# A change to a kernel

A Trainium2 kernel in raw Bass. Each change is traced through the code before it is run; then its result is given, and at the end why.

## The inputs

From the reference program:

~~~python
kernel_name = 'mk_perceiver_d1_seqx_r4_887c45'
~~~

The reference program's inputs, by name, type and shape:

~~~text
x: float32 [16, 64, 1024]
ctx_1024: float32 [16, 1601, 256]
mask_SxS2_ff0: float32 [64, 1601]
L0_attn_w_gate: float32 [2752, 1024]
L0_attn_w_up: float32 [2752, 1024]
L0_attn_w_down: float32 [1024, 2752]
L0_ffn_router_w: float32 [8, 1024]
L0_ffn_router_b: float32 [8]
L0_ffn_A: float32 [8, 16, 1024]
L0_ffn_Bm: float32 [8, 1024, 16]
~~~

## The kernel

This version passes the check below. Parts that the changes do not touch are left out, as marked.

~~~python
from contextlib import ExitStack
import numpy as np
import concourse.bass as bass
import concourse.mybir as mybir
F32 = mybir.dt.float32
F32R = mybir.dt.float32r
BF16 = mybir.dt.bfloat16
I32 = mybir.dt.int32
ALU = mybir.AluOpType
ACT = mybir.ActivationFunctionType
AX = mybir.AxisListType
B, S, D = 16, 64, 1024
T, HD = 1601, 32
NH, NG = 32, 8
I = 2752
# ... lines 16 to 18 left out
P = 128
# ... lines 20 to 25 left out
TC = (T + P - 1) // P
TLAST = T - (TC - 1) * P
HALF_G = NG // 2
# ... lines 29 to 31 left out
IC = (I + P - 1) // P
ILAST = I - (IC - 1) * P
# ... lines 34 to 45 left out
    def sb(name, shape, dt):
        return ctx.enter_context(nc.sbuf_tensor(f"{phase}_{name}", shape, dt))
    def ps(name, shape):
        return ctx.enter_context(nc.psum_tensor(f"{phase}_{name}", shape, F32))
    def sem(name):
        sems.append(nc.alloc_semaphore(f"{phase}_{name}"))
        return sems[-1]
    return sb, ps, sem
class LayerNorm:
    def __init__(self, nc, ctx, name):
        sem = places(nc, ctx, name)[2]
# ... lines 57 to 64 left out
    def vector(self, dve, x, out, n, gain, out_ready):
# ... lines 66 to 71 left out
        dve.tensor_scalar(self.mv[:, 1:2], self.mv[:, 1:2], EPS, None, ALU.add).then_inc(self.var_ready, 1)
# ... lines 73 to 81 left out
def query_stacks(nc, x, ctx_nat, qstack, q_norms, k_norms):
    with ExitStack() as ctx:
        sb, ps, sem = places(nc, ctx, "queries")
        xt = sb("xt", [P, 2, D], F32)
        q = sb("q", [P, 2, D], F32)
        q3 = sb("q3", [P, 2, NH, 3, HD], F32)
        stack = sb("stack", [3 * HD, 2, 2, NH, S], F32R)
        eye = sb("eye", [P, P], F32)
        BLK = NH // 4
        bank = [ps(f"qT{i}", [P, 512]) for i in range(BLK)]
        ln = LayerNorm(nc, ctx, "ln1")
        KSLOTS = 4
        kn = sb("kn", [P, KSLOTS, TC, NG, HD], F32)
# ... lines 95 to 151 left out
        def _(dve):
            dve.memset(k_norms[:, :, :, :], 0.0).then_inc(k_cleared, 1)
            dve.wait_ge(k_cleared, 1)
            def sum_keys(b):
                dve.wait_ge(k_squared, b + 1)
                dve.tensor_reduce(k_norms[:, b, 0:TC - 1, :], kn[:, b % KSLOTS, 0:TC - 1], AX.X, ALU.add)
                dve.tensor_reduce(k_norms[0:TLAST, b, TC - 1, :], kn[0:TLAST, b % KSLOTS, TC - 1], AX.X, ALU.add
                                  ).then_inc(k_summed, 1)
            def queries(t):
# ... lines 161 to 164 left out
                ln.vector(dve, xt[:, j, :], q[:, j, :], t, HD ** -0.5, q_ready)
# ... lines 166 to 168 left out
                for r in range(3):
                    last = dve.tensor_copy(q3[:, j, :, r, :], q[:, j, :].rearrange("p (h d) -> p h d", d=HD))
# ... lines 171 to 174 left out
                dve.tensor_reduce(q_norms[:, t * NH:(t + 1) * NH], q[:, j, :].rearrange("p (h d) -> p h d", d=HD),
                                  AX.X, ALU.add).then_inc(normed, 1)
            queries(0)
            for t in range(TILES):
                if t + 1 < TILES:
                    queries(t + 1)
                for n in range(BLK):
                    dve.wait_ge(hi_done, t * BLK + n + 1)
                    lo = stack[2 * HD:, t % 2, :, 4 * n:4 * n + 4, :]
                    src = bank[n][2 * HD:3 * HD, :].rearrange("p (h b s) -> p b h s", b=2, s=S)
# ... lines 185 to 193 left out
        def _(act):
            ln.scalar(act, 0)
            for t in range(TILES):
# ... lines 197 to 201 left out
                for n in range(BLK):
                    act.wait_ge(turned, t * BLK + n + 1)
                    src = bank[n][0:3 * HD, :].rearrange("p (h b s) -> p b h s", b=2, s=S)
                    for b in range(2):
                        last = act.copy(stack[:, j, b, 4 * n:4 * n + 4, :], src[:, b])
                    last.then_inc(hi_done, 1)
        @block.tensor
        def _(pe):
            pe.wait_ge(eye_ready, 2)
            for t in range(TILES):
                pe.wait_ge(q3_ready, t + 1)
                for n in range(BLK):
                    if t >= 1:
                        pe.wait_ge(lo_done, (t - 1) * BLK + n + 1)
                    for k in range(4):
                        last = pe.transpose(bank[n][0:3 * HD, k * P:(k + 1) * P],
                                            q3[:, t % 2, 4 * n + k].rearrange("p r d -> p (r d)"), eye[:, :])
                    last.then_inc(turned, 1)
def attention(nc, x, ctx_nat, ctx_t, mask, qstack, shifts, x1):
    with ExitStack() as ctx:
        sb, ps, sem = places(nc, ctx, "attn")
        SPLIT = 3 * HD
        ROWS = SPLIT + 2
        TE = T + T % 2
        kraw = sb("kraw", [P, 2, T], F32)
        khi = sb("khi", [P, T], F32R)
        klo = sb("klo", [P, T], F32R)
        kstack = sb("kstack", [ROWS, 2, HALF_G, TE], F32R)
        qs = sb("qs", [ROWS, 2, HALF_Q], F32R)
        vraw = sb("vraw", [P, 2, TC, HALF_G * HD], F32)
        vaug = sb("vaug", [P, 2, TC, HALF_G, HD + 1], F32)
# ... lines 233 to 239 left out
        probs = sb("probs", [P, 2, 512], F32)
        o_sb = sb("o_sb", [HD + 1, 2, 256], F32)
# ... lines 242 to 245 left out
        ones = sb("ones", [P, T], F32)
        row_scores = ps("row_scores", [P, 2048])
        scores = ps("scores", [P, 2, 512])
        o_acc = ps("o_acc", [P, 512])
# ... lines 250 to 256 left out
        kraw_full = [sem(f"kraw_full{u}") for u in range(2)]
        vraw_full = [sem(f"vraw_full{u}") for u in range(2)]
        stack_full = [[sem(f"stack_full{u}{p}") for p in range(2)] for u in range(2)]
# ... lines 260 to 262 left out
        khi_done = sem("khi_done")
# ... lines 264 to 271 left out
        exp_done = sem("exp_done")
        pv_done = sem("pv_done")
# ... lines 274 to 281 left out
        STACK = 7 * 16
        MAX_AT = {2 * m: m for m in range(8)}
        SHIFT_AT, TURN_AT = 17, 15
        rows = lambda c: P if c < TC - 1 else TLAST
        start_at_one = (x_added, pv_done, x1_stored, o_turned, exp_done, o_copied, o_normed)
        block = ctx.enter_context(nc.Block())
        def load_kraw(sp, b, u):
            sp.dma_start(kraw[:, u, :], ctx_t[bass.ds(b * 2 + u, 1)].rearrange("o p t -> (o p) t")
                         ).then_inc(kraw_full[u], 16)
        def load_vraw(sp, b, u):
            v = ctx_nat[bass.ds(b, 1), :, u * P:(u + 1) * P]
            sp.dma_start(vraw[:, u, 0:TC - 1, :],
                         v[:, 0:(TC - 1) * P].rearrange("o (c p) d -> p (o c) d", p=P)).then_inc(vraw_full[u], 16)
            sp.dma_start(vraw[0:TLAST, u, TC - 1, :],
                         v[:, (TC - 1) * P:T].rearrange("o p d -> (o p) d")).then_inc(vraw_full[u], 16)
        def load_stack(sp, b, u, p):
            for g in (2 * p, 2 * p + 1):
                for r, part in enumerate((khi, klo, khi)):
                    sp.dma_start(kstack[r * HD:(r + 1) * HD, u, g, 0:T].bitcast(F32),
                                 part[g * HD:(g + 1) * HD, :].bitcast(F32)).then_inc(stack_full[u][p], 16)
            cols = slice(p * 512, (p + 1) * 512)
            sp.dma_start(qs[0:SPLIT, u, cols].bitcast(F32),
                         qstack[bass.ds(b, 1), :, u * HALF_Q + p * 512:u * HALF_Q + (p + 1) * 512]
                         .rearrange("o p n -> (o p) n")).then_inc(stack_full[u][p], 16)
# ... lines 306 to 312 left out
        def _(sp):
# ... lines 314 to 320 left out
            for u in range(2):
                sp.wait_ge(khi_done, u + 1)
# ... lines 323 to 326 left out
            def unit(b, u, last):
# ... lines 328 to 336 left out
                if not last:
                    sp.wait_ge(khi_done, n + 3)
                    sp.wait_ge(klo_done, n + 3)
                    sp.wait_ge(pv_done, n * STEPS + TC + 1)
# ... lines 341 to 343 left out
                if not last:
                    sp.wait_ge(pv_done, n * STEPS + STEPS + 1)
# ... lines 346 to 356 left out
        def _(pool):
            identity(pool, eye[:, :], eye_ready)
            pool.memset(pickf[:, :], 0.0).then_inc(const_ready, 1)
            pool.memset(ones[:, :], 1.0).then_inc(const_ready, 1)
# ... lines 361 to 367 left out
            def split_low(n, u):
                pool.wait_ge(khi_done, n + 1)
                pool.tensor_tensor(klo[:, :], kraw[:, u, :], khi[:, :].bitcast(F32),
                                   ALU.subtract).then_inc(klo_done, 1)
            def augment(n, b, u):
                pool.wait_ge(vraw_full[u], (b + 1) * 32)
                pool.sem_inc(past_wait[2])
                vr = vraw[:, u].rearrange("p c (g d) -> p c g d", d=HD)
                for c in range(TC - 1):
                    pool.tensor_copy(vaug[:, u, c, :, 0:HD], vr[:, c])
                pool.tensor_copy(vaug[0:TLAST, u, TC - 1, :, 0:HD], vr[0:TLAST, TC - 1]).then_inc(vaug_done, 1)
            split_low(0, 0)
            augment(0, 0, 0)
            for p in range(2):
                pool.wait_ge(stack_full[0][p], STACK)
            split_low(1, 1)
            def unit(b, u, last):
                n = b * 2 + u
                if not (last and u == 1):
                    b_next = b if u == 0 else b + 1
                    pool.wait_ge(pv_done, n * STEPS + 1)
                    augment(n + 1, b_next, 1 - u)
                if not last:
                    for p in range(2):
                        pool.wait_ge(stack_full[1 - u][p], (b_next + 1) * STACK)
                    split_low(n + 2, u)
# ... lines 394 to 399 left out
        def _(dve):
# ... lines 401 to 404 left out
            for u in range(2):
                for g in range(HALF_G):
                    dve.tensor_copy(kstack[SPLIT:ROWS, u, g, 0:T], ones[SPLIT:ROWS, :]).then_inc(mask_hi, 1)
                dve.tensor_copy(kstack[:, u, :, T:TE], ones[0:ROWS, 0:HALF_G * (TE - T)].unsqueeze(2)).then_inc(mask_hi, 1)
# ... lines 409 to 412 left out
            def round_keys(n, b, u):
                dve.wait_ge(kraw_full[u], (b + 1) * 16)
                dve.tensor_copy(khi[:, :], kraw[:, u, :]).then_inc(khi_done, 1)
            def row_max(n, m):
# ... lines 417 to 420 left out
                dve.tensor_tensor_reduce(junk[:, :], row_scores[:, 0:T], mask2[:, :], 1.0, -FMAX,
                                         ALU.add, ALU.max, maxima[:, m:m + 1]).then_inc(max_done, 1)
# ... lines 423 to 429 left out
            def normalise(n, b, u, p):
                m = n * 2 + p
                o = misc[:, 0:4 * (HD + 1)].rearrange("p (q d) -> p q d", d=HD + 1)
# ... lines 433 to 435 left out
                dve.reciprocal(rden[:, :], o[:, :, HD]).then_inc(rden_ready, 1)
                dve.wait_ge(rden_ready, m + 1)
                out = xo[:, :].rearrange("s (q h d) -> s h q d", h=2, d=HD)
                q0 = 8 * u + 4 * p
                for h in range(2):
                    half = slice(h * S, (h + 1) * S)
                    last = dve.tensor_tensor(out[:, h, q0:q0 + 4, :], o[half, :, 0:HD],
                                             rden[half, :].unsqueeze(2).broadcast_to([S, 4, HD]), ALU.mult)
                last.then_inc(o_normed, 1)
                if u == 1 and p == 1:
                    dve.wait_ge(o_normed, m + 2)
                    dve.wait_ge(xr_full, (b + 1) * 16)
                    dve.tensor_tensor(xo[:, :], xo[:, :], xr[:, :], ALU.add).then_inc(x_added, 1)
            round_keys(0, 0, 0)
            for p in range(2):
                dve.wait_ge(stack_full[0][p], STACK)
            round_keys(1, 0, 1)
# ... lines 453 to 455 left out
            def unit(b, u, last):
# ... lines 457 to 459 left out
                if more:
                    for m in range(8):
                        row_max(n + 1, m)
                        if m == 1 and not last:
                            for p in range(2):
                                dve.wait_ge(stack_full[1 - u][p], (b_next + 1) * STACK)
                            round_keys(n + 2, b + 1, u)
# ... lines 467 to 476 left out
        def _(act):
            def unit(b, u):
                n = b * 2 + u
                for k in range(STEPS):
                    c = k % TC
                    act.wait_ge(scores_ready, n * STEPS + k + 1)
                    if k >= 2:
                        act.wait_ge(pv_done, n * STEPS + k)
                    else:
                        act.wait_ge(pv_done, n * STEPS + 1)
                    act.activation(probs[0:rows(c), k % 2, :], scores[0:rows(c), k % 2, :],
                                   ACT.Exp).then_inc(exp_done, 1)
                    if c == TC - 1:
                        p = k // TC
                        act.wait_ge(pv_done, n * STEPS + k + 2)
                        act.wait_ge(o_turned, n * 2 + p + 1)
                        for j in range(2):
                            last = act.copy(o_sb[:, j, :], o_acc[j * 64:j * 64 + HD + 1, 0:256])
# ... lines 495 to 499 left out
        def _(pe):
# ... lines 501 to 503 left out
            def max_tile(n, b, u, m):
                if m % 4 == 0:
                    pe.wait_ge(stack_full[u][m // 4], (b + 1) * STACK)
# ... lines 507 to 518 left out
            def score(n, b, u, k):
                p, c = k // TC, k % TC
                if k >= 2:
                    pe.wait_ge(exp_done, n * STEPS + k)
                else:
                    pe.wait_ge(exp_done, n * STEPS + 1)
                if k == 0:
                    pe.wait_ge(shift_full[u], (b + 1) * 16)
                t = slice(c * P, c * P + rows(c))
                out = scores[0:rows(c), k % 2, :]
# ... lines 529 to 534 left out
            def weigh(n, u, k):
                p, c = k // TC, k % TC
                pe.wait_ge(exp_done, n * STEPS + k + 2)
# ... lines 538 to 541 left out
                for j in range(2):
                    last = pe.matmul(o_acc[j * 64:j * 64 + HD + 1, 0:256], vaug[0:rows(c), u, c, 2 * p + j, :],
                                     probs[0:rows(c), k % 2, j * 256:(j + 1) * 256],
                                     start=(c == 0), stop=(c == TC - 1))
                last.then_inc(pv_done, 1)
            def turn_output(n, p, maxima_turned):
# ... lines 548 to 551 left out
                for j in range(2):
                    for h in range(2):
                        at = (2 * j + h) * (HD + 1)
                        last = pe.transpose(misc[:, at:at + HD + 1], o_sb[:, j, h * P:(h + 1) * P],
                                            eye[0:HD + 1, 0:HD + 1])
                last.then_inc(o_turned, 1)
            for m in range(8):
                max_tile(0, 0, 0, m)
            turn_maxima(0, 0)
            def unit(b, u, last):
                n = b * 2 + u
                more = not (last and u == 1)
                b_next = b if u == 0 else b + 1
                score(n, b, u, 0)
                for k in range(STEPS):
                    if k + 1 < STEPS:
                        score(n, b, u, k + 1)
                    weigh(n, u, k)
                    if more and k in MAX_AT:
                        max_tile(n + 1, b_next, 1 - u, MAX_AT[k])
                    if k == TURN_AT:
                        turn_output(n, 0, n + 1)
                    if more and k == SHIFT_AT:
                        turn_maxima(n + 1, n * 2 + 1)
                turn_output(n, 1, n + 2 if more else n + 1)
            with pe.Fori(0, B - 1) as b:
                for u in range(2):
                    unit(b, u, False)
            for u in range(2):
                unit(B - 1, u, True)
def score_bound(nc, q_norms, k_norms, mask, bound, bounded):
    with ExitStack() as ctx:
        sb, ps, sem = places(nc, ctx, "bound")
        mk = sb("mk", [P, T], F32)
        most = sb("most", [P, 3], F32)
        all_most = sb("all_most", [P, 3], F32)
        low = sb("low", [P, 1], F32)
        prod = sb("prod", [P, 1], F32)
        ok = sb("ok", [P, 2], F32)
        mk_full = sem("mk_full")
        step = sem("step")
        reduced = sem("reduced")
        prod_ready = sem("prod_ready")
        bound_ready = sem("bound_ready")
        block = ctx.enter_context(nc.Block())
        @block.sync
        def _(sp):
            sp.dma_start(mk[0:S, :], mask).then_inc(mk_full, 16)
        @block.scalar
        def _(act):
            act.wait_ge(prod_ready, 1)
            act.activation(bound, prod[:, :], ACT.Sqrt).then_inc(bound_ready, 1)
        @block.vector
        def _(dve):
            dve.memset(most[:, :], 0.0).then_inc(step, 1)
            dve.wait_ge(step, 1)
            dve.wait_ge(mk_full, 16)
            dve.tensor_reduce(most[:, 1:2], k_norms[:, :, :, :].rearrange("p b c g -> p (b c g)"), AX.X,
                              ALU.max).then_inc(step, 1)
            dve.tensor_reduce(most[:, 0:1], q_norms, AX.X, ALU.max).then_inc(step, 1)
            dve.tensor_reduce(low[0:S, :], mk[0:S, :], AX.X, ALU.max).then_inc(step, 1)
            dve.wait_ge(step, 4)
            dve.scalar_tensor_tensor(most[0:S, 2:3], low[0:S, :], -1.0, low[0:S, :], ALU.mult,
                                     ALU.max).then_inc(step, 1)
            dve.wait_ge(reduced, 1)
            dve.tensor_tensor(prod[:, :], all_most[:, 0:1], all_most[:, 1:2], ALU.mult).then_inc(step, 1)
            dve.tensor_scalar(ok[:, 0:1], all_most[:, 2:3], MASK_MOST, None, ALU.is_le).then_inc(step, 1)
            dve.wait_ge(step, 7)
            dve.scalar_tensor_tensor(bounded, prod[:, :], BOUND_MOST ** 2, ok[:, 0:1], ALU.is_le,
                                     ALU.mult).then_inc(step, 1)
            dve.tensor_scalar(prod[:, :], prod[:, :], 1.001, None, ALU.mult).then_inc(prod_ready, 1)
            dve.wait_ge(bound_ready, 1)
        @block.gpsimd
        def _(pool):
            pool.wait_ge(step, 5)
            pool.partition_all_reduce(all_most[:, :], most[:, :], P, bass.bass_isa.ReduceOp.max).then_inc(reduced, 1)
def attention_bounded(nc, x, ctx_nat, ctx_t, mask, bound, qstack, x1):
    with ExitStack() as ctx:
        sb, ps, sem = places(nc, ctx, "fast")
        SPLIT = 3 * HD
        SLOTS = 2
        RING = 4
        AHEAD = 2
# ... lines 635 to 640 stand in the diff
        kstack = sb("kstack", [SPLIT, 2, HALF_G, T], F32R)
        qs = sb("qs", [SPLIT, 2, HALF_Q], F32R)
        vraw = sb("vraw", [P, 2, TC, HALF_G * HD], F32)
        mask_s = sb("mask_s", [S, T], F32)
        row_most = sb("row_most", [S, 1], F32)
# ... lines 646 to 651 stand in the diff
        xr = sb("xr", [S, D], F32)
        xo = sb("xo", [S, D], F32)
        eye = sb("eye", [P, P], F32)
        scores = ps("scores", [P, SLOTS, WIDE])
        o_acc = ps("o_acc", [P, 2, 512])
        misc = ps("misc", [P, 512])
        ones_ready = sem("ones_ready")
        eye_ready = sem("eye_ready")
        mask_full = sem("mask_full")
        mask_step = sem("mask_step")
        mask_turned = sem("mask_turned")
        mask_copied = sem("mask_copied")
        kraw_full = [sem(f"kraw_full{u}") for u in range(2)]
        vraw_full = [sem(f"vraw_full{u}") for u in range(2)]
        stack_full = [sem(f"stack_full{u}") for u in range(2)]
        xr_full = sem("xr_full")
        khi_done = sem("khi_done")
        klo_done = sem("klo_done")
        scores_ready = sem("scores_ready")
# ... lines 671 to 676 stand in the diff
        o_normed = sem("o_normed")
        x_added = sem("x_added")
        x1_stored = sem("x1_stored")
# ... lines 680 to 686 stand in the diff
            with eng.Fori(1, UNITS // LAP - 1) as lap:
                for j in range(LAP):
                    unit(lap * LAP + j, lap * (LAP // 2) + j // 2, j, looped=True)
            for n in range(UNITS - LAP, UNITS):
                unit(n, n // 2, n % LAP)
        block = ctx.enter_context(nc.Block())
        def load_kraw(sp, b, u):
            sp.dma_start(kraw[:, u, :], ctx_t[bass.ds(b * 2 + u, 1)].rearrange("o p t -> (o p) t")
                         ).then_inc(kraw_full[u], 16)
        def load_vraw(sp, b, u):
            v = ctx_nat[bass.ds(b, 1), :, u * P:(u + 1) * P]
            sp.dma_start(vraw[:, u, 0:TC - 1, :],
                         v[:, 0:(TC - 1) * P].rearrange("o (c p) d -> p (o c) d", p=P)).then_inc(vraw_full[u], 16)
            sp.dma_start(vraw[0:TLAST, u, TC - 1, :],
                         v[:, (TC - 1) * P:T].rearrange("o p d -> (o p) d")).then_inc(vraw_full[u], 16)
        def load_stack(sp, b, u):
            for g in range(HALF_G):
                for r, part in enumerate((khi, klo, khi)):
                    sp.dma_start(kstack[r * HD:(r + 1) * HD, u, g, :].bitcast(F32),
                                 part[g * HD:(g + 1) * HD, :].bitcast(F32)).then_inc(stack_full[u], 16)
            sp.dma_start(qs[0:SPLIT, u, :].bitcast(F32),
                         qstack[bass.ds(b, 1), :, u * HALF_Q:(u + 1) * HALF_Q]
                         .rearrange("o p n -> (o p) n")).then_inc(stack_full[u], 16)
        @block.sync
        def _(sp):
            sp.dma_start(mask_s[:, :], mask).then_inc(mask_full, 16)
            for u in range(2):
                load_kraw(sp, 0, u)
                load_vraw(sp, 0, u)
            for u in range(2):
                sp.wait_ge(khi_done, u + 1)
                sp.wait_ge(klo_done, u + 1)
                load_stack(sp, 0, u)
                if u == 0:
                    load_kraw(sp, 1, 0)
            def store(b):
                sp.wait_ge(x_added, b + 1)
                sp.dma_start(x1[bass.ds(b * S, S), :], xo[:, :]).then_inc(x1_stored, 16)
            def unit(n, b, j, looped=False):
                u = j % 2
                more = looped or n + 2 < UNITS
                if looped or n + 3 < UNITS:
                    sp.wait_ge(klo_done, n + 2)
                    load_kraw(sp, b + 1 if u == 0 else b + 2, 1 - u)
                if u == 0:
                    if looped or n > 0:
                        store(b - 1)
                    sp.dma_start(xr[:, :], x[bass.ds(b * S, S), :]).then_inc(xr_full, 16)
                if more:
                    sp.wait_ge(khi_done, n + 3)
                    sp.wait_ge(klo_done, n + 3)
                    sp.wait_ge(scores_ready, n * TC + TC)
                    load_stack(sp, b + 1, u)
                    sp.wait_ge(pv_done, n * TC + TC)
                    load_vraw(sp, b + 1, u)
            over_units(sp, unit)
            store(B - 1)
            sp.wait_ge(x1_stored, 16 * B)
        @block.gpsimd
        def _(pool):
            identity(pool, eye[:, :], eye_ready)
            pool.memset(ones[:, :], 1.0).then_inc(ones_ready, 1)
            def split_low(n, u):
                pool.wait_ge(khi_done, n + 1)
                pool.tensor_tensor(klo[:, :], kraw[:, u, :], khi[:, :].bitcast(F32),
                                   ALU.subtract).then_inc(klo_done, 1)
            split_low(0, 0)
            pool.wait_ge(stack_full[0], STACK)
# ... lines 755 to 763 stand in the diff
            dve.wait_ge(mask_full, 16)
            dve.tensor_reduce(row_most[:, :], mask_s[:, :], AX.X, ALU.max).then_inc(mask_step, 1)
# ... lines 766 to 777 stand in the diff
                for c in range(c0, c1):
                    last = dve.tensor_copy(mask_t[0:rows(c), c, :], misc[0:rows(c), (c - c0) * S:(c - c0 + 1) * S])
                last.then_inc(mask_copied, 1)
            dve.wait_ge(mask_copied, 4)
            def add_mask(n, j, k, looped):
                g = n * TC + k
                at = j * TC + k
                dve.wait_ge(scores_ready, g + 1)
                if looped or g >= SLOTS:
                    dve.wait_ge(exp_done, g + 1 - SLOTS)
                m = mask_t[0:rows(k), k, :].unsqueeze(1).broadcast_to([rows(k), WIDE // S, S])
                dve.tensor_tensor(masked[0:rows(k), at % SLOTS, :].rearrange("p (h s) -> p h s", s=S),
                                  scores[0:rows(k), at % SLOTS, :].rearrange("p (h s) -> p h s", s=S), m,
                                  ALU.add).then_inc(mask_added, 1)
            def normalise(n, b, u):
                turned = misc[:, :].rearrange("p (w q g d) -> p w q g d", w=2, q=2, g=HALF_G)
                dve.wait_ge(o_turned, n + 1)
                dve.reciprocal(rden[:, :, :], turned[:, 1, :, :, 0]).then_inc(rden_ready, 1)
                dve.wait_ge(rden_ready, n + 1)
                out = xo[:, :].rearrange("s (u g q h d) -> s u h q g d", u=2, g=HALF_G, q=2, h=2)
                for h in range(2):
                    half = slice(h * S, (h + 1) * S)
                    last = dve.tensor_tensor(out[:, u, h], turned[half, 0],
                                             rden[half, :, :].unsqueeze(3).broadcast_to([S, 2, HALF_G, HD]), ALU.mult)
                last.then_inc(o_normed, 1)
                if u == 1:
                    dve.wait_ge(o_normed, n + 1)
                    dve.wait_ge(xr_full, b * 16 + 16)
                    dve.tensor_tensor(xo[:, :], xo[:, :], xr[:, :], ALU.add).then_inc(x_added, 1)
            def unit(n, b, j, looped=False):
# ... lines 808 to 816 stand in the diff
                        normalise(n - 1, b if u == 1 else b - 1, 1 - u)
            over_units(dve, unit)
# ... lines 819 to 826 stand in the diff
            def unit(n, b, j, looped=False):
                for k in range(TC):
                    g = n * TC + k
                    at = j * TC + k
# ... lines 831 to 840 stand in the diff
        def _(pe):
            pe.wait_ge(eye_ready, 2)
            pe.wait_ge(ones_ready, 1)
            pe.wait_ge(mask_step, 2)
            for q in range(4):
                if q >= 1:
                    pe.wait_ge(mask_copied, q)
                for c in range(4 * q, min(4 * q + 4, TC)):
                    last = pe.transpose(misc[0:rows(c), (c % 4) * S:(c % 4 + 1) * S],
                                        mask_s[:, c * P:c * P + rows(c)], eye[0:S, 0:S])
                last.then_inc(mask_turned, 1)
            pe.wait_ge(mask_copied, 4)
            def score(n, b, j, k, looped):
                u, c = j % 2, k
                g = n * TC + k
                at = (j * TC + k) % SLOTS
                if c == 0:
                    pe.wait_ge(stack_full[u], b * STACK + STACK)
                if looped or g >= SLOTS:
                    pe.wait_ge(mask_added, g + 1 - SLOTS)
                t = slice(c * P, c * P + rows(c))
                for q in range(HALF_G):
                    last = pe.matmul(scores[0:rows(c), at, q * 256:(q + 1) * 256], kstack[:, u, q, t],
                                     qs[:, u, q * 256:(q + 1) * 256], start=True, stop=True)
                last.then_inc(scores_ready, 1)
            def weigh(n, b, j, c, looped):
                u = j % 2
                at = (j * TC + c) % RING
                pe.wait_ge(exp_done, n * TC + c + 1)
                if c == 0:
                    pe.wait_ge(vraw_full[u], b * 32 + 32)
# ... lines 872 to 886 stand in the diff
                    pe.wait_ge(o_normed, n)
                pe.sem_inc(past_wait[1])
                for q in range(4):
                    last = pe.transpose(misc[:, q * P:(q + 1) * P], od_sb[:, q * P:(q + 1) * P], eye[:, :])
                last.then_inc(o_turned, 1)
            for k in range(AHEAD):
                score(0, 0, 0, k, False)
            def unit(n, b, j, looped=False):
                for k in range(TC):
                    if k + AHEAD < TC:
                        score(n, b, j, k + AHEAD, looped)
# ... lines 898 to 906 stand in the diff
        sb, ps, sem = places(nc, ctx, "z")
        xt = sb("xt2", [P, TILES, D], F32)
        z = sb("z", [P, 2, D], F32)
        eye = sb("eye", [P, P], F32)
        bank = [ps(f"zT{i}", [P, 4, P]) for i in range(4)]
        ln = LayerNorm(nc, ctx, "ln2")
        eye_ready = sem("eye_ready")
        x_full = [sem(f"x2_full{t}") for t in range(TILES)]
        z_ready = sem("z_ready")
        turned = sem("z_turned")
        hi_done = sem("z_hi_done")
        lo_done = sem("z_lo_done")
        block = ctx.enter_context(nc.Block())
        @block.sync
        def _(sp):
            for t in range(TILES):
                sp.dma_start(xt[:, t, :], x1[t * P:(t + 1) * P, :]).then_inc(x_full[t], 16)
        @block.gpsimd
        def _(pool):
            identity(pool, eye[:, :], eye_ready)
        @block.vector
        def _(dve):
            def normalise(t):
                dve.wait_ge(x_full[t], 16)
                if t >= 2:
                    dve.wait_ge(turned, 2 * (t - 1))
                ln.vector(dve, xt[:, t, :], z[:, t % 2, :], t, 1.0, z_ready)
            normalise(0)
            for t in range(TILES):
                if t + 1 < TILES:
                    normalise(t + 1)
                for h in range(2):
                    dve.wait_ge(hi_done, 2 * t + h + 1)
                    ks, ts = slice(4 * h, 4 * h + 4), slice(t * P, (t + 1) * P)
                    dve.tensor_tensor(z_lo[:, ks, ts], bank[(2 * t + h) % 4][:, :, :], z_hi[:, ks, ts].bitcast(F32),
                                      ALU.subtract).then_inc(lo_done, 1)
        @block.scalar
        def _(act):
            ln.scalar(act, 0)
            for t in range(TILES):
                if t + 1 < TILES:
                    ln.scalar(act, t + 1)
                for h in range(2):
                    act.wait_ge(turned, 2 * t + h + 1)
                    act.copy(z_hi[:, 4 * h:4 * h + 4, t * P:(t + 1) * P],
                             bank[(2 * t + h) % 4][:, :, :]).then_inc(hi_done, 1)
        @block.tensor
        def _(pe):
            pe.wait_ge(eye_ready, 2)
            for t in range(TILES):
                pe.wait_ge(z_ready, t + 1)
                for h in range(2):
                    if t >= 2:
                        pe.wait_ge(lo_done, 2 * t + h - 3)
                    for k in range(4):
                        last = pe.transpose(bank[(2 * t + h) % 4][:, k, :],
                                            z[:, t % 2, (4 * h + k) * P:(4 * h + k + 1) * P], eye[:, :])
                    last.then_inc(turned, 1)
class Search:
    ROUNDS = 32
    STEPS = 7
    def __init__(self, nc, ctx, name, thr, need):
        sb, _, sem = places(nc, ctx, name)
        self.thr, self.need = thr, need
        self.mag = sb("mag", [P, GROUP, I], F32)
        self.below = sb("below", [P, GROUP, I], BF16)
        self.bitf = sb("bitf", [P, GROUP], F32)
        self.bit = sb("bit", [P, GROUP], I32)
        self.cand = sb("cand", [P, GROUP], I32)
        self.taken = sb("taken", [P, GROUP], I32)
        self.fewer = sb("fewer", [P, GROUP], F32)
        self.limit = sb("limit", [P, GROUP], F32)
        self.count = sb("count", [P, GROUP], F32)
        self.upto = sb("upto", [P, GROUP], F32)
        self.short = sb("short", [P, GROUP], F32)
        self.mag_full = [sem(f"mag_full{t}") for t in range(GROUP)]
        self.mag_ready = sem("mag_ready")
        self.cand_ready = sem("cand_ready")
        self.step_done = sem("step_done")
        self.counted = sem("counted")
# ... lines 987 to 1005 left out
    def vector(self, dve):
# ... lines 1007 to 1014 left out
        with dve.Fori(0, self.ROUNDS) as n:
            base = n * self.STEPS + 4
            dve.wait_ge(self.cand_ready, n + 1)
            for t in range(self.MINE):
                last = dve.tensor_scalar(self.below[:, t, :], self.mag[:, t, :], self.cand[:, t:t + 1].bitcast(F32),
                                         None, ALU.is_lt, ALU.add, accum_out=self.count[:, t:t + 1])
# ... lines 1021 to 1037 left out
    def settle(self, dve):
        a, m = slice(0, self.MINE), slice(self.MINE, GROUP)
        dve.wait_ge(self.cand_ready, self.ROUNDS + 1)
        for t in range(self.MINE, GROUP):
            last = dve.tensor_scalar(self.below[:, t - self.MINE, :], self.mag[:, t, :],
                                     self.thr[:, t:t + 1].bitcast(F32), None, ALU.is_le, ALU.add,
                                     accum_out=self.upto[:, t:t + 1])
        last.then_inc(self.settled, 1)
        dve.tensor_scalar(self.need[:, a], self.count[:, a], -1.0, float(KEEP_OUT), ALU.mult,
                          ALU.add).then_inc(self.settled, 1)
# ... lines 1048 to 1051 left out
        dve.tensor_scalar(self.count[:, m], self.count[:, m], float(I), None, ALU.add).then_inc(self.settled, 1)
        dve.tensor_copy(self.taken[:, m], self.short[:, m]).then_inc(self.settled, 1)
        dve.wait_ge(self.settled, 6)
        dve.tensor_tensor(self.thr[:, m], self.thr[:, m], self.taken[:, m], ALU.add).then_inc(self.settled, 1)
# ... lines 1056 to 1059 left out
        dve.tensor_tensor(self.count[:, m], self.count[:, m], self.upto[:, m], ALU.add).then_inc(self.settled, 1)
        dve.wait_ge(self.settled, 10)
        dve.tensor_scalar(self.need[:, m], self.count[:, m], -1.0, float(KEEP_OUT), ALU.mult,
                          ALU.add).then_inc(self.settled, 1)
def project(nc, name, w, z_hi, z_lo, out, search=None):
    with ExitStack() as ctx:
        sb, ps, sem = places(nc, ctx, name)
# ... lines 1067 to 1071 left out
        bank = [ps(f"bank{i}", [P, 512]) for i in range(BANKS)]
# ... lines 1073 to 1150 left out
def kept_rows(nc, group, s_in, u_in, thr, need, h_hi, h_lo):
    with ExitStack() as ctx:
        sb, ps, sem = places(nc, ctx, f"kept{group}")
# ... lines 1154 to 1160 left out
        bank = [ps(f"hT{i}", [P, 4, P]) for i in range(QUADS)]
# ... lines 1162 to 1195 left out
        def _(dve):
            def lows(t):
                for c in range(QUADS):
# ... lines 1199 to 1201 left out
                    for k0, k1, rows in pieces(c):
                        last = dve.tensor_tensor(h_lo[0:rows, k0:k1, out],
                                                 bank[c][0:rows, k0 - 4 * c:k1 - 4 * c, :],
                                                 h_hi[0:rows, k0:k1, out].bitcast(F32), ALU.subtract)
                    last.then_inc(lo_done, 1)
            for t in range(GROUP):
# ... lines 1208 to 1213 left out
                dve.tensor_tensor_scan(rank[:, :], equal[:, :], equal[:, :], 0.0, ALU.add,
# ... lines 1215 to 1219 left out
                dve.scalar_tensor_tensor(equal[:, :], mag[:, t % 2], v, equal[:, :],
                                         ALU.is_gt, ALU.add).then_inc(keep_done, 1)
# ... lines 1222 to 1228 left out
        def _(act):
            for t in range(GROUP + 1):
# ... lines 1231 to 1237 left out
                for c in range(QUADS):
                    n = (t - 1) * QUADS + c
                    act.wait_ge(turned, n + 1)
                    for k0, k1, rows in pieces(c):
                        last = act.copy(h_hi[0:rows, k0:k1, (t - 1) * P:t * P],
                                        bank[c][0:rows, k0 - 4 * c:k1 - 4 * c, :])
# ... lines 1244 to 1257 left out
def down(nc, group, w_down, h_hi, h_lo, x1, x2, search=None):
    with ExitStack() as ctx:
        sb, ps, sem = places(nc, ctx, f"down{group}")
# ... lines 1261 to 1273 left out
        rows = lambda k: P if k < IC - 1 else ILAST
# ... lines 1275 to 1277 left out
        def _(sp):
            r = group * GROUP * P
            for k in range(IC):
                if k >= RAWS:
                    sp.wait_ge(lo_done, k - RAWS + 1)
                sp.dma_start(raw[0:rows(k), k % RAWS, :],
                             w_down[k * P:k * P + rows(k), :]).then_inc(raw_full[k % RAWS], 16)
# ... lines 1285 to 1293 left out
        def round_high(copy, eng, k):
# ... lines 1295 to 1297 left out
            copy(hi[0:rows(k), k % 2, :], raw[0:rows(k), k % RAWS, :]).then_inc(hi_done, 1)
        def take_low(eng, k):
            eng.wait_ge(hi_done, k + 1)
            eng.tensor_tensor(lo[0:rows(k), k % 2, :], raw[0:rows(k), k % RAWS, :],
                              hi[0:rows(k), k % 2, :].bitcast(F32), ALU.subtract).then_inc(lo_done, 1)
# ... lines 1303 to 1309 left out
        def _(act):
# ... lines 1311 to 1314 left out
            else:
                for k in range(IC):
                    round_high(act.copy, act, k)
        @block.vector
        def _(dve):
# ... lines 1320 to 1326 left out
            for t in range(GROUP):
                dve.tensor_tensor(xin[:, t, :], acc[:, t, :], xin[:, t, :], ALU.add).then_inc(added, 1)
        @block.tensor
        def _(pe):
            for k in range(IC):
                pe.wait_ge(lo_done, k + 1)
                for t in range(GROUP):
                    ts = slice(t * P, (t + 1) * P)
                    for a, (hp, wp) in enumerate(((h_hi, hi), (h_hi, lo), (h_lo, hi))):
                        for o in range(0, D, 512):
                            last = pe.matmul(acc[:, t, o:o + 512], hp[0:rows(k), k, ts],
                                             wp[0:rows(k), k % 2, o:o + 512],
                                             start=(k == 0 and a == 0), stop=(k == IC - 1 and a == 2))
                last.then_inc(product_done, 1)
def mixture(nc, x2, router_wt, router_b, a_t, b_t, out):
    with ExitStack() as ctx:
        sb, ps, sem = places(nc, ctx, "mix")
# ... lines 1344 to 1406 left out
        def _(act):
# ... lines 1408 to 1411 left out
            for t in range(TILES):
                if t + 1 < TILES:
                    ln.scalar(act, t + 1)
                for q in range(2):
# ... lines 1416 to 1418 left out
                    act.copy(zt[:, t % 2, 4 * q:4 * q + 4, :], zbank[q][:, :, :]).then_inc(zt_ready, 1)
            act.wait_ge(gate_ready, 1)
            act.activation(gate[:, 1, :], diff[:, :], ACT.Exp).then_inc(exp_ready, 1)
            for t in range(TILES):
# ... lines 1423 to 1425 left out
                act.copy(hwt[:, t % 2, :], tbank[:, (t % 2) * P:(t % 2 + 1) * P]).then_inc(hwt_ready, 1)
        @block.vector
        def _(dve):
# ... lines 1429 to 1435 left out
            for t in range(TILES):
# ... lines 1437 to 1439 left out
                dve.tensor_tensor(left[:, 0, t, :], hbank[:, (t % 2) * 256:(t % 2) * 256 + E], bias[:, :], ALU.add)
# ... lines 1441 to 1443 left out
            for r in range(2):
# ... lines 1445 to 1454 left out
                if r == 0:
                    dve.scalar_tensor_tensor(left[:, 1], first[:, 0], -FMAX, left[:, 0],
                                             ALU.mult, ALU.add).then_inc(step, 1)
# ... lines 1458 to 1460 left out
            dve.tensor_scalar(total[:, :], gate[:, 1, :], 1.0, None, ALU.add).then_inc(step, 1)
# ... lines 1462 to 1469 left out
            dve.tensor_tensor(wts[:, :, :], first[:, 0], first[:, 1], ALU.add).then_inc(step, 1)
# ... lines 1471 to 1479 left out
            for t in range(TILES):
# ... lines 1481 to 1483 left out
                dve.tensor_tensor(xt[:, t, :], obank[:, t % 2, :], xt[:, t, :], ALU.add).then_inc(added, 1)
# ... lines 1485 to 1516 left out
def program(nc, x, ctx_nat, ctx_t, mask, w_gate, w_up, w_down, router_wt, router_b, a_t, b_t, out):
    qstack = nc.dram_tensor("qstack", [B, 3 * HD, NH * S], F32, kind="Internal").ap()
# ... lines 1519 to 1524 left out
        sb = places(nc, ctx, "scores")[0]
# ... lines 1526 to 1579 left out
~~~

## The check

Each version is built for the chip and then run in the instruction-level simulator with its race detector on. The run must end, and the outputs must be finite and agree with the reference within bounds. A version can fail by a data race, a semaphore race, a deadlock, NaN or inf, wrong values, a read of memory that it has not written, or a refusal by the build. The simulator fills memory that was never written with NaN and refuses most reads of bytes that still belong to an earlier tile. The race detector takes semaphore waits and drains, with what follows from them, as order. Queue order serves between TensorE's matmuls and transposes, except in the row-tile case below; on another engine it does not order a compute instruction's write after an earlier compute instruction's read, whatever the distance. It also counts as data races, when nothing orders them, two engines on one PSUM bank and 32-partition quadrant, reads included; two matmuls from different row tiles of one tiling mode into one bank and quadrant; and two Pool instructions in which different Q7 cores both read or both write the same 16 partitions, the cores being counted from each operand's start partition. A wait on an engine's compute instruction covers its earlier compute instructions. Most reads of SBUF or PSUM bytes last written under another tensor's name are refused, padding included.

## Change 1, to the kernel above

~~~diff
--- before.py
+++ after.py
@@ -635,6 +635,8 @@
         UNITS = 2 * B
         LAP = 4
         WIDE = HALF_G * 256
+        PAIRS = TC // 2
+        PAIRS_HELD = 3
         kraw = sb("kraw", [P, 2, T], F32)
         khi = sb("khi", [P, T], F32R)
         klo = sb("klo", [P, T], F32R)
@@ -646,6 +648,7 @@
         mask_t = sb("mask_t", [P, TC, S], F32)
         masked = sb("masked", [P, SLOTS, WIDE], F32)
         probs = sb("probs", [P, RING, WIDE], F32)
+        pair = sb("pair", [P, PAIRS_HELD, WIDE], F32)
         ones = sb("ones", [P, HD], F32)
         od_sb = sb("od_sb", [P, 512], F32)
         rden = sb("rden", [P, 2, HALF_G], F32)
@@ -671,6 +674,8 @@
         mask_added = sem("mask_added")
         exp_done = sem("exp_done")
         pv_done = sem("pv_done")
+        paired = sem("paired")
+        den_done = sem("den_done")
         o_copied = sem("o_copied")
         o_turned = sem("o_turned")
         rden_ready = sem("rden_ready")
@@ -680,7 +685,7 @@
         past_wait = [sem(f"past_wait_{e}") for e in ("vector", "tensor", "gpsimd")]
         STACK = 13 * 16
         rows = lambda c: P if c < TC - 1 else TLAST
-        COPY_AT, TURN_AT, NORM_AT, KEYS_AT = 1, 3, 5, 4
+        COPY_AT, TURN_AT, NORM_AT, KEYS_AT, LOW_AT, LAG = 2, 4, 6, 4, 3, 3
         def over_units(eng, unit):
             for n in range(LAP):
                 unit(n, n // 2, n)
@@ -755,9 +760,16 @@
             split_low(1, 1)
             def unit(n, b, j, looped=False):
                 u = j % 2
-                if looped or n + 2 < UNITS:
-                    pool.wait_ge(stack_full[1 - u], (b + 1 if u == 0 else b + 2) * STACK)
-                    split_low(n + 2, u)
+                for p in range(PAIRS):
+                    if p == LOW_AT and (looped or n + 2 < UNITS):
+                        pool.wait_ge(stack_full[1 - u], (b + 1 if u == 0 else b + 2) * STACK)
+                        split_low(n + 2, u)
+                    pool.wait_ge(exp_done, n * TC + 2 * p + 2)
+                    if looped or n * PAIRS + p >= PAIRS_HELD:
+                        pool.wait_ge(den_done, n * PAIRS + p + 1 - PAIRS_HELD)
+                    at = j * TC + 2 * p
+                    pool.tensor_tensor(pair[:, p % PAIRS_HELD, :], probs[:, at % RING, :],
+                                       probs[:, (at + 1) % RING, :], ALU.add).then_inc(paired, 1)
             over_units(pool, unit)
         @block.vector
         def _(dve):
@@ -766,12 +778,6 @@
             dve.wait_ge(mask_step, 1)
             dve.tensor_scalar(mask_s[:, :], mask_s[:, :], row_most[:, 0:1], bound[0:S, :], ALU.subtract,
                               ALU.subtract).then_inc(mask_step, 1)
-            def round_keys(n, b, u):
-                dve.wait_ge(kraw_full[u], b * 16 + 16)
-                dve.tensor_copy(khi[:, :], kraw[:, u, :]).then_inc(khi_done, 1)
-            round_keys(0, 0, 0)
-            dve.wait_ge(stack_full[0], STACK)
-            round_keys(1, 0, 1)
             for q in range(4):
                 c0, c1 = 4 * q, min(4 * q + 4, TC)
                 dve.wait_ge(mask_turned, q + 1)
@@ -808,9 +814,6 @@
                 u = j % 2
                 for k in range(TC):
                     add_mask(n, j, k, looped)
-                    if k == KEYS_AT and (looped or n + 2 < UNITS):
-                        dve.wait_ge(stack_full[1 - u], (b + 1 if u == 0 else b + 2) * STACK)
-                        round_keys(n + 2, b + 1, u)
                     if k == NORM_AT and (looped or n > 0):
                         if u == 1 and (looped or b > 0):
                             dve.wait_ge(x1_stored, b * 16)
@@ -819,8 +822,15 @@
             normalise(UNITS - 1, B - 1, 1)
         @block.scalar
         def _(act):
+            def round_keys(n, b, u):
+                act.wait_ge(kraw_full[u], b * 16 + 16)
+                act.copy(khi[:, :], kraw[:, u, :]).then_inc(khi_done, 1)
+            round_keys(0, 0, 0)
+            act.wait_ge(stack_full[0], STACK)
+            round_keys(1, 0, 1)
             def copy_output(n, j, looped):
                 act.wait_ge(pv_done, n * TC + TC)
+                act.wait_ge(den_done, n * PAIRS + PAIRS)
                 if looped or n > 0:
                     act.wait_ge(o_turned, n)
                 act.copy(od_sb[:, :], o_acc[:, j % 2, :]).then_inc(o_copied, 1)
@@ -831,10 +841,17 @@
                     act.wait_ge(mask_added, g + 1)
                     if looped or g >= RING:
                         act.wait_ge(pv_done, g + 1 - RING)
+                        if k >= RING:
+                            act.wait_ge(paired, n * PAIRS + (k - RING) // 2 + 1)
+                        else:
+                            act.wait_ge(paired, n * PAIRS - PAIRS + min((k - RING + TC) // 2 + 1, PAIRS))
                     act.activation(probs[0:rows(k), at % RING, :], masked[0:rows(k), at % SLOTS, :],
                                    ACT.Exp).then_inc(exp_done, 1)
                     if k == COPY_AT and (looped or n > 0):
                         copy_output(n - 1, j - 1, looped)
+                    if k == KEYS_AT and (looped or n + 2 < UNITS):
+                        act.wait_ge(stack_full[1 - j % 2], (b + 1 if j % 2 == 0 else b + 2) * STACK)
+                        round_keys(n + 2, b + 1, j % 2)
             over_units(act, unit)
             copy_output(UNITS - 1, 1, True)
         @block.tensor
@@ -872,15 +889,25 @@
                     if looped or n >= 2:
                         pe.wait_ge(o_copied, n - 1)
                 for q in range(HALF_G):
-                    pe.matmul(o_acc[q * HD:(q + 1) * HD, j % 2, 0:256],
-                              vraw[0:rows(c), u, c, q * HD:(q + 1) * HD],
-                              probs[0:rows(c), at, q * 256:(q + 1) * 256],
-                              start=(c == 0), stop=(c == TC - 1), skip_group_check=True)
+                    last = pe.matmul(o_acc[q * HD:(q + 1) * HD, j % 2, 0:256],
+                                     vraw[0:rows(c), u, c, q * HD:(q + 1) * HD],
+                                     probs[0:rows(c), at, q * 256:(q + 1) * 256],
+                                     start=(c == 0), stop=(c == TC - 1), skip_group_check=True)
+                    if q == HALF_G - 1 and c < TC - 1:
+                        last.then_inc(pv_done, 1)
+                if c == TC - 1:
+                    for q in range(HALF_G):
+                        last = pe.matmul(o_acc[q * HD:(q + 1) * HD, j % 2, 256:512], ones[0:rows(c), :],
+                                         probs[0:rows(c), at, q * 256:(q + 1) * 256],
+                                         start=False, stop=False, skip_group_check=True)
+                    last.then_inc(pv_done, 1)
+            def total_up(n, j, p):
+                pe.wait_ge(paired, n * PAIRS + p + 1)
                 for q in range(HALF_G):
-                    last = pe.matmul(o_acc[q * HD:(q + 1) * HD, j % 2, 256:512], ones[0:rows(c), :],
-                                     probs[0:rows(c), at, q * 256:(q + 1) * 256],
-                                     start=False, stop=(c == TC - 1), skip_group_check=True)
-                last.then_inc(pv_done, 1)
+                    last = pe.matmul(o_acc[q * HD:(q + 1) * HD, j % 2, 256:512], ones[:, :],
+                                     pair[:, p % PAIRS_HELD, q * 256:(q + 1) * 256],
+                                     start=False, stop=(p == PAIRS - 1), skip_group_check=True)
+                last.then_inc(den_done, 1)
             def turn_output(n, looped):
                 pe.wait_ge(o_copied, n + 1)
                 if looped or n > 0:
@@ -898,9 +925,16 @@
                     elif looped or n + 1 < UNITS:
                         score(n + 1, b if j % 2 == 0 else b + 1, (j + 1) % LAP, k + AHEAD - TC, looped)
                     weigh(n, b, j, k, looped)
+                    p = (k - LAG) // 2
+                    if (k - LAG) % 2 == 1:
+                        if p >= 0:
+                            total_up(n, j, p)
+                        elif looped or n > 0:
+                            total_up(n - 1, j - 1, p + PAIRS)
                     if k == TURN_AT and (looped or n > 0):
                         turn_output(n - 1, looped)
             over_units(pe, unit)
+            total_up(UNITS - 1, 1, PAIRS - 1)
             turn_output(UNITS - 1, True)
 def transposed_split(nc, x1, z_hi, z_lo):
     with ExitStack() as ctx:
~~~

### Trace

1. The diff by hunk:
   - Constants PAIRS and PAIRS_HELD are added.
   - SBUF `pair` is [128, 3, 1024] F32, and semaphores `paired` and `den_done` are new.
   - COPY_AT, TURN_AT and NORM_AT each move up by one. LOW_AT=3 and LAG=3 are new.
   - Pool gains pairwise sums of `probs` into `pair`, with `split_low` at p=3.
   - `round_keys` moves from the vector engine to the scalar engine.
   - `copy_output` also waits on `den_done`, and the exponentials also wait on `paired`.
   - `weigh` issues the ones-matmul only for the last chunk.
   - `total_up` adds `pair` into `o_acc[..., 256:512]`, called from the tensor unit loop and once at the end.

2. Sizes. T=1601 gives TC=13 and TLAST=65, so PAIRS=6, covering chunks 0 to 11, with chunk 12 alone. `pair` takes 3·1024·4 = 12288 bytes. The large tensors of the phase sum to about 152 KiB with it: kstack 51232, probs 16384, vraw 13312, kraw 12808, qs and masked 8192 each, khi, klo and mask_s 6404 each, and the rest smaller. The Trainium skill's SBUF page gives about 208 KiB usable, so space is not tight. PSUM is unchanged at seven banks.

3. Operands. Pool reads `probs` and writes `pair`, all SBUF on partitions 0 to 127, so each Q7 core keeps its own 16 partitions. Chunks 0 to 11 have 128 rows, so every byte that `pair` sums was written by an Exp. The scalar engine's copy of `kraw` to `khi` is SBUF to SBUF, and the later `khi` readers wait on `khi_done`, which moved with it. Legal as printed.

4. Can an Exp overwrite a `probs` slot before Pool has read it? For k≥4 the wait is `paired` ≥ 6n + (k-4)//2 + 1, covering the pair that holds chunk k-4. For k=0 of unit n the old chunk is 9, in pair 4, and the wait is 6n-6+min(9//2+1, 6) = 6n-1, five pairs of the previous unit. For k=1 and 2 it is six pairs. For k=3 the old chunk is 12, which has no pair; `min` gives six. `pv_done` covers the matmul readers. Closed.

5. Key rounding. At k=4 the scalar engine waits `stack_full[1-u]` for unit n+1, which the sync engine loads during its unit n-1 once `scores_ready`, `khi_done` n+2 and `klo_done` n+2 allow. Pool's `split_low(n+2)` at p=3 needs `khi_done` n+3, issued after Exp k=4, and the pairs before it need chunks up to 5. Nothing in that chain waits back on itself, since Exp k=5 needs only pair 0 of its unit.

6. Accumulation bits. `weigh` at c=0 has `start=True` on columns 0:256 of each quadrant. The Trainium skill's PSUM page says this clears the bits of the whole bank in that quadrant, so the first later `start=False` matmul on 256:512 overwrites. `total_up(n, j, 0)` comes after `weigh(n, b, j, 0)` in issue order. Sound so far.

7. Which trips call `total_up`? The lines are `p = (k - LAG) // 2` and `if (k - LAG) % 2 == 1:`, with Python floor semantics.
   - k=4: difference 1, p=0.
   - k=6: p=1. k=8: p=2. k=10: p=3.
   - k=12: difference 9, p=4.
   - k=0: difference -3, and -3 % 2 is 1. p=-2, so with n>0 the call is `total_up(n - 1, j - 1, 4)`.
   - k=2: difference -1, p=-1, giving `total_up(n - 1, j - 1, 5)`.

   TC is odd, so the parity does not carry across the unit boundary. Pair 4 of unit n-1 is totalled at k=12 of its own unit and again at k=0 of unit n. Each unit but the last therefore gets seven calls, not six; the last gets 0 to 4 in its loop and 5 from the closing call.

8. Does the duplicate change the value? Its wait, `paired` ≥ 6(n-1)+5, is already met, and slot 4%3=1 still holds pair 4. It adds pair 4 into the denominator columns with `start=False`. Two of thirteen chunks are counted twice, so the denominator is too large by roughly 15 percent where the copy sees it.

9. What do the extra increments do to `den_done`? Unit 0 gives 5 by k=12. Unit 1 at k=0 raises it to 6 with the duplicate, and at k=2 to 7 with the real pair 5. The scalar engine reaches `copy_output(0, ...)` at k=2 of unit 1 with `act.wait_ge(den_done, n * PAIRS + PAIRS)`, which is 6. The duplicate meets it, so the wait no longer covers `total_up(0, 0, 5)`.

10. Is that copy ordered with pair 5 by another path? The copy reads all of `o_acc[:, 0, :]`. It follows Exp 15 (k=2 of unit 1), whose `mask_added` 16 leads to `scores_ready` 16, from score(1, k=2), issued at trip 0. `pv_done` ≥ 13 is earlier still. On the tensor side, trip 2 runs `weigh(1, ..., 2)` after `exp_done` 16, then the four matmuls of pair 5 into `o_acc[..., 0, 256:512]`. The tensor engine's wait covers Exp 15 but not the copy issued behind it; its `o_copied` wait comes only at trip 4. Both sides are released by the same Exp and touch the same bank and all four quadrants, with no order between them. The PSUM page says a scalar read and a tensor write there collide.

11. Does the surplus also break the `pair` guard on Pool? Pool's write of pair p in unit n needs `exp_done` for chunk 2p+1, hence score 2p+1, issued at trip 2p-1, whereas `total_up` of p-3 is at trip 2p-2. For p=1 the duplicate at trip 0 precedes score(n, 3) at trip 1. Those reads stay ordered even with a loose count. Later units only add surplus, so the copy's wait grows looser still.

12. Could it hang? Increments are only in excess, so no `den_done` wait starves. A single engine's matmuls increment that semaphore, so no semaphore race arises from it.

13. Weighing. Two faults come from the negative trip at k=0: a doubled pair in the denominator, and a copy of `o_acc` released one `total_up` early. The second is an unordered access on one PSUM bank in the first unit boundary, before any output can be compared. The forecast is a data race on `o_acc`, with wrong values behind it, provided the bounded path is the one run; the lines choosing it are left out.

Verdict before the run: it fails with a data race (chance of passing: 3 in 100).

### Result

The version failed with a data race.

~~~text
PsumBankConflict: PSUM bank conflict (core 0): PE WRITE(fast_o_acc) and the earlier Activation READ(fast_o_acc) both use PSUM bank 4, partitions 0-31, and nothing orders them: the earlier instruction is Activation instruction #157 and engine PE is only synchronized with Activation instructions through #156.
Prior Instruction I-2862 : ACT TensorCopy wait:S[fast_den_done]>=6 out=[dt.float32@fast_od_sb_set:[[512, 128], [1, 512]]] in=[dt.float32@fast_o_acc_set:[[1024, 128], [1, 512]]]  update:S[fast_o_copied]++1
Current Instruction I-3968 :  PE Matmult wait:S[fast_paired]>=6 out=[dt.float32@fast_o_acc_set+256:[[1024, 32], [1, 256]]] in=[dt.float32@fast_pair_set+2048:[[3072, 128], [1, 256]], dt.float32@fast_ones_set:[[32, 128], [1, 32]]] start_tensor_calc=False stop_tensor_calc=True tile_size=(128, 32) tile_position=(0, 0) 
~~~

## Trying a fix

Steps 7, 9 and 10 found this fault. The message's Matmult waiting on `fast_paired` ≥ 6 is `total_up(0, 0, 5)`; Activation #157 is the copy waiting on `fast_den_done` ≥ 6, which the repeated pair 4 satisfied. Only p = -1 may carry into the next unit.

~~~diff
--- before.py
+++ after.py
@@ -930,5 +930,5 @@
                         if p >= 0:
                             total_up(n, j, p)
-                        elif looped or n > 0:
+                        elif p == -1 and (looped or n > 0):
                             total_up(n - 1, j - 1, p + PAIRS)
                     if k == TURN_AT and (looped or n > 0):
~~~

Each unit now totals pairs 0 to 4 at k = 4 to 12 and pair 5 at k = 2 of the next, or in the closing call. That is six increments, so the copy's count covers pair 5. Pool's wait for pair 2 now needs that trip; it depends on Exp 2 and earlier work only, so no cycle shows. What remains is a second fault hidden by the early stop, such as one around the moved key rounding. Chance of passing: 88 in 100.

The patched version passed the check.

The pass confirms that six `total_up` calls per unit leave the copy's wait sound and that no second fault in this check lay behind the race; the patched version was not run on a chip. The patch cures the fault. It drops only the repeated pair and keeps the pairwise sums, the moved key rounding and the printed lags. The closing `total_up(UNITS - 1, 1, PAIRS - 1)` was already right.

## Why change 1 failed

The rule comes from the check's text: two engines on one PSUM bank and quadrant need an order. Before the change the last ones-matmul of a unit carried its final `pv_done`, so the copy's one wait covered every write to its bank. A chip is harmed too: the Trainium skill's PSUM page says that a TensorE write meeting a ScalarE read raises `PSUM_COLLISION`, with mostly wrong data.

The trace in hindsight. The forecast was right. Step 7 decided it by running the remainder through k=0. Step 9 turned the duplicate into a count that frees the copy early, and step 10 showed that no other path orders it.

The run also shows that the bounded path is taken, which step 13 left to unseen lines. Step 8's inflated denominator never came to a comparison in the failing run, because that run ended at the race. Its rough 15 percent assumes similar weights per chunk. The patched version drops the second count of pair 4, and its outputs agree with the reference.

Step 11's slot guard agrees with the code for p from 1 to 5: the last `total_up` of the slot's old pair is at trip 2p-2, before score 2p+1 at trip 2p-1. One trip number does not hold at p=0. There the old pair is pair 3 of the unit before, totalled at that unit's trip 10, and score 1 is issued at its trip 12, so the order holds there too.

To carry over. When work is deferred across a loop boundary by a lag and a remainder test, list every trip, negative offsets included, and count calls per unit. A surplus increment can release a counted wait before the work it stands for.
